# A change to a kernel

A Trainium2 kernel in Tile for eight cores. Each change is traced through the code before it is run; then its result is given, and at the end why.

## The reference

~~~python
import numpy as np
import jax
import jax.numpy as jnp
def _softmax(x, axis=-1):
    return jax.nn.softmax(x, axis=axis)
def _gelu(x):
    return jax.nn.gelu(x, approximate=True)
def _silu(x):
    return jax.nn.silu(x)
def _sigmoid(x):
    return jax.nn.sigmoid(x)
def _layernorm(x, axis=-1, eps=1e-05):
    m = jnp.mean(x, axis=axis, keepdims=True)
    v = jnp.var(x, axis=axis, keepdims=True)
    return (x - m) / jnp.sqrt(v + eps)
def _scatter_add(tgt, idx, src, axis=0):
    return tgt.at[idx].add(src)
def _segment_sum(src, seg, n):
    return jax.ops.segment_sum(src, seg, n)
kernel_name = 'mk_adaln_d1_jaxref_r8_a4953c'
def setup_float32(seed: int=0):
    np.random.seed(seed)
    _w = jnp.asarray
    def _L0_attn_setup():
        import jax, jax.numpy as jnp
        import numpy as np
        import math
        DIM_EMBD = 128
        N_HEADS = 16
        DIM_HEAD = DIM_EMBD // N_HEADS
        LAMBDA_INIT = 0.8
        EPS = 1e-05
        key = jax.random.key(0)
        ks = jax.random.split(key, 9)
        B, N = (2, 256)
        d2 = 2 * DIM_HEAD * N_HEADS
        xavier = lambda k, shp: jax.random.uniform(k, shp, jnp.float32, -1.0, 1.0) * math.sqrt(6.0 / (shp[0] + shp[1]))
        return {'X': jax.random.normal(ks[0], (B, N, DIM_EMBD), jnp.float32), 'W_q': xavier(ks[1], (d2, DIM_EMBD)), 'W_k': xavier(ks[2], (d2, DIM_EMBD)), 'W_v': xavier(ks[3], (d2, DIM_EMBD)), 'W_o': xavier(ks[4], (DIM_EMBD, d2)), 'lambda_q1': jax.random.normal(ks[5], (N_HEADS, DIM_HEAD), jnp.float32), 'lambda_k1': jax.random.normal(ks[6], (N_HEADS, DIM_HEAD), jnp.float32), 'lambda_q2': jax.random.normal(ks[7], (N_HEADS, DIM_HEAD), jnp.float32), 'lambda_k2': jax.random.normal(ks[8], (N_HEADS, DIM_HEAD), jnp.float32), 'rms_scale': jnp.ones((2 * DIM_HEAD,), jnp.float32)}
    _L0_attn_in = _L0_attn_setup()
    def _L0_ffn_setup():
        import jax, jax.numpy as jnp
        import numpy as np
        TOP_K = 2
        NUM_EXPERTS = 8
        B, T, H, F = (4, 256, 128, 512)
        key = jax.random.key(0)
        ks = jax.random.split(key, 6)
        s_in = 1.0 / np.sqrt(H)
        s_ff = 1.0 / np.sqrt(F)
        return {'x': jax.random.normal(ks[0], (B, T, H), dtype=jnp.float32), 'router_w': jax.random.normal(ks[1], (NUM_EXPERTS, H), dtype=jnp.float32) * s_in, 'router_b': jax.random.normal(ks[2], (NUM_EXPERTS,), dtype=jnp.float32) * 0.01, 'gate_w': jax.random.normal(ks[3], (NUM_EXPERTS, F, H), dtype=jnp.float32) * s_in, 'up_w': jax.random.normal(ks[4], (NUM_EXPERTS, F, H), dtype=jnp.float32) * s_in, 'down_w': jax.random.normal(ks[5], (NUM_EXPERTS, H, F), dtype=jnp.float32) * s_ff}
    _L0_ffn_in = _L0_ffn_setup()
    _L0_c = _w((lambda *s: np.random.randn(*s).astype(np.float32) * 0.05)(32, 128))
    _L0_wmod = _w((lambda *s: np.random.randn(*s).astype(np.float32) * 0.05)(128, 6 * 128) * 128 ** (-0.5))
    _d = {'L0_attn_X': _L0_attn_in['X'], 'L0_attn_W_q': _L0_attn_in['W_q'], 'L0_attn_W_k': _L0_attn_in['W_k'], 'L0_attn_W_v': _L0_attn_in['W_v'], 'L0_attn_W_o': _L0_attn_in['W_o'], 'L0_attn_lambda_q1': _L0_attn_in['lambda_q1'], 'L0_attn_lambda_k1': _L0_attn_in['lambda_k1'], 'L0_attn_lambda_q2': _L0_attn_in['lambda_q2'], 'L0_attn_lambda_k2': _L0_attn_in['lambda_k2'], 'L0_attn_rms_scale': _L0_attn_in['rms_scale'], 'L0_ffn_router_w': _L0_ffn_in['router_w'], 'L0_ffn_router_b': _L0_ffn_in['router_b'], 'L0_ffn_gate_w': _L0_ffn_in['gate_w'], 'L0_ffn_up_w': _L0_ffn_in['up_w'], 'L0_ffn_down_w': _L0_ffn_in['down_w'], 'L0_c': _L0_c, 'L0_wmod': _L0_wmod}
    _x0 = _d['L0_attn_X']
    _d['L0_attn_X'] = jax.random.normal(jax.random.fold_in(jax.random.key(0), 1), (32, 256, 128), dtype=_x0.dtype)
    del _x0
    return _d
def reference_float32(L0_attn_X, L0_attn_W_q, L0_attn_W_k, L0_attn_W_v, L0_attn_W_o, L0_attn_lambda_q1, L0_attn_lambda_k1, L0_attn_lambda_q2, L0_attn_lambda_k2, L0_attn_rms_scale, L0_ffn_router_w, L0_ffn_router_b, L0_ffn_gate_w, L0_ffn_up_w, L0_ffn_down_w, L0_c, L0_wmod):
    def _L0_attn_ref(X, W_q, W_k, W_v, W_o, lambda_q1, lambda_k1, lambda_q2, lambda_k2, rms_scale):
        import jax, jax.numpy as jnp
        import numpy as np
        import math
        DIM_EMBD = 128
        N_HEADS = 16
        DIM_HEAD = DIM_EMBD // N_HEADS
        LAMBDA_INIT = 0.8
        EPS = 1e-05
        B, N, _ = X.shape
        H, dh = (N_HEADS, DIM_HEAD)
        def split_heads(Y):
            return Y.reshape(B, N, H, 2 * dh).transpose(0, 2, 1, 3)
        Q = split_heads(X @ W_q.T)
        K = split_heads(X @ W_k.T)
        V = split_heads(X @ W_v.T)
        Q1, Q2 = (Q[..., :dh], Q[..., dh:])
        K1, K2 = (K[..., :dh], K[..., dh:])
        lam = jnp.exp(jnp.sum(lambda_q1 * lambda_k1, -1)) - jnp.exp(jnp.sum(lambda_q2 * lambda_k2, -1)) + LAMBDA_INIT
        lam = lam[None, :, None, None]
        scaling = 1.0 / math.sqrt(dh)
        causal = jnp.tril(jnp.ones((N, N), jnp.bool_))
        neg_inf = jnp.float32(-jnp.inf)
        A1 = jnp.einsum('bhqd,bhkd->bhqk', Q1, K1) * scaling
        A2 = jnp.einsum('bhqd,bhkd->bhqk', Q2, K2) * scaling
        A1 = jnp.where(causal, A1, neg_inf)
        A2 = jnp.where(causal, A2, neg_inf)
        attn = jax.nn.softmax(A1, -1) - lam * jax.nn.softmax(A2, -1)
        O = jnp.einsum('bhqk,bhkd->bhqd', attn, V)
        rms = jnp.sqrt(jnp.mean(O * O, -1, keepdims=True) + EPS)
        O = O / rms * rms_scale * (1.0 - LAMBDA_INIT)
        O = O.transpose(0, 2, 1, 3).reshape(B, N, H * 2 * dh)
        return O @ W_o.T
    def _L0_ffn_ref(x, router_w, router_b, gate_w, up_w, down_w):
        import jax, jax.numpy as jnp
        import numpy as np
        TOP_K = 2
        NUM_EXPERTS = 8
        B, T, H, F = (4, 256, 128, 512)
        logits = jnp.einsum('bth,eh->bte', x, router_w) + router_b
        topv, topi = jax.lax.top_k(logits, TOP_K)
        gates = jax.nn.softmax(topv, axis=-1)
        def body(acc, inputs):
            e, gw, uw, dw = inputs
            w = jnp.sum(gates * (topi == e), axis=-1)
            h = jax.nn.silu(jnp.einsum('bth,fh->btf', x, gw)) * jnp.einsum('bth,fh->btf', x, uw)
            y = jnp.einsum('btf,hf->bth', h, dw)
            return (acc + y * w[..., None], None)
        init = jnp.zeros_like(x)
        xs = (jnp.arange(NUM_EXPERTS), gate_w, up_w, down_w)
        out, _ = jax.lax.scan(body, init, xs)
        return out
    x = L0_attn_X
    mod = (_silu(L0_c) @ L0_wmod).reshape(L0_c.shape[0], 6, 1, -1)
    sa, ca, ga, sb, cb, gb = (mod[:, 0], mod[:, 1], mod[:, 2], mod[:, 3], mod[:, 4], mod[:, 5])
    ga = (2 * (ga >= 0) - 1) * jnp.maximum(jnp.abs(ga), 0.25)
    gb = (2 * (gb >= 0) - 1) * jnp.maximum(jnp.abs(gb), 0.25)
    h = _layernorm(x, axis=-1) * (1 + ca) + sa
    x = x + ga * _L0_attn_ref(h, L0_attn_W_q, L0_attn_W_k, L0_attn_W_v, L0_attn_W_o, L0_attn_lambda_q1, L0_attn_lambda_k1, L0_attn_lambda_q2, L0_attn_lambda_k2, L0_attn_rms_scale)
    h = _layernorm(x, axis=-1) * (1 + cb) + sb
    x = x + gb * _L0_ffn_ref(h, L0_ffn_router_w, L0_ffn_router_b, L0_ffn_gate_w, L0_ffn_up_w, L0_ffn_down_w)
    return x
_drawn_inputs = setup_float32
def setup_float32(seed=0):
    import zlib
    import numpy as np
    out = dict(_drawn_inputs(seed))
    spreads = {'L0_attn_rms_scale': (1.0, 0.6)}
    factors = {'L0_ffn_router_b': 22.641}
    for name, (base, spread) in spreads.items():
        noise = np.random.default_rng([zlib.crc32(name.encode()), seed]).standard_normal(out[name].shape)
        drawn = base * np.exp(spread * noise) if base else spread * noise
        out[name] = jnp.asarray(drawn.astype(out[name].dtype))
    for name, factor in factors.items():
        out[name] = (out[name] * factor).astype(out[name].dtype)
    return out
def setup_inputs():
    return {k: jnp.asarray(v).astype(jnp.bfloat16) for k, v in setup_float32(0).items()}
def reference(**inputs):
    out = reference_float32(**{k: v.astype(jnp.float32) for k, v in inputs.items()})
    return jax.tree.map(lambda v: v.astype(jnp.bfloat16), out)
~~~

## The kernel

This version passes the check below.

~~~python
import concourse.bass as bass
import concourse.tile as tile
from concourse import mybir
from concourse.masks import make_identity
F32 = mybir.dt.float32
BF16 = mybir.dt.bfloat16
ALU = mybir.AluOpType
AF = mybir.ActivationFunctionType
I32 = mybir.dt.int32
AX = mybir.AxisListType
def input_shard_spec():
    sh = ("core_a", "core_b", "hbm")
    return {
        "L0_attn_X": (sh, None, None),
        "L0_c": (sh, None),
    }
def kernel(tc, ins, outs):
    nc = tc.nc
    pe, dve, act, pool, sp = nc.tensor, nc.vector, nc.scalar, nc.gpsimd, nc.sync
    x_in = ins["L0_attn_X"]
    NT, NB, NE = 8, 4, 8
    with (
        tc.sbuf_pool(name="const", bufs=1) as cst,
        tc.sbuf_pool(name="work", bufs=2) as wk,
        tc.sbuf_pool(name="probs", bufs=2) as wp,
        tc.psum_pool(name="psc", bufs=2) as psc,
        tc.psum_pool(name="pac", bufs=1) as pac,
        tc.psum_pool(name="pgu", bufs=2) as pgu,
        tc.psum_pool(name="pms", bufs=1) as pms,
    ):
        def view(t, shape, dt):
            n = 1
            for d in shape[1:]:
                n *= d
            t = t[:] if dt == F32 else t[:].bitcast(dt)
            t = t[:shape[0], :n]
            if len(shape) == 3:
                t = t.rearrange("p (a b) -> p a b", b=shape[2])
            elif len(shape) == 4:
                t = t.rearrange("p (a b c) -> p a b c", b=shape[2], c=shape[3])
            return t
        def misc(shape, dt=F32):
            return view(pms.tile([128, 512], F32, name="ms", tag="ms"), shape, dt)
        def gbank(shape, dt=F32):
            return view(pgu.tile([128, 512], F32, name="gu", tag="gu"), shape, dt)
        def sbank():
            return psc.tile([128, 2, 512], F32, name="sc", tag="sc")
        x_sb = cst.tile([128, NT, 128], BF16, name="x_sb")
        xv = x_in.rearrange("b (s p) d -> p (b s) d", p=128)
        wraw = cst.tile([128, 6, 128], BF16, name="wraw")
        c_sb = cst.tile([4, 128], BF16, name="c_sb")
        wmod = cst.tile([128, 768], BF16, name="wmod")
        def wload(eng, i, n):
            eng.dma_start(out=wraw[:, 2 * i:2 * i + 2, :], in_=ins[n].rearrange("(a p) d -> p a d", p=128))
        act.dma_start(out=c_sb[:], in_=ins["L0_c"][:, :])
        sp.dma_start(out=x_sb[:, 0:2, :], in_=xv[:, 0:2, :])
        act.dma_start(out=wmod[:], in_=ins["L0_wmod"][:, :])
        wload(sp, 1, "L0_attn_W_k")
        wload(sp, 0, "L0_attn_W_q")
        wload(sp, 2, "L0_attn_W_v")
        sp.dma_start(out=x_sb[:, 2:8, :], in_=xv[:, 2:8, :])
        lam_raw = cst.tile([128, 4, 128], BF16, name="lam_raw")
        for i, n in enumerate(["lambda_q1", "lambda_k1", "lambda_q2", "lambda_k2"]):
            sp.dma_start(out=lam_raw[:, i, :], in_=ins["L0_attn_" + n].rearrange("h d -> (h d)").partition_broadcast(128))
        wo_raw = cst.tile([128, 256], BF16, name="wo_raw")
        sp.dma_start(out=wo_raw[:], in_=ins["L0_attn_W_o"][:, :])
        rms_bc = cst.tile([128, 16], BF16, name="rms_bc")
        sp.dma_start(out=rms_bc[:], in_=ins["L0_attn_rms_scale"][:].partition_broadcast(128))
        rb_bc = cst.tile([128, 8], BF16, name="rb_bc")
        sp.dma_start(out=rb_bc[:], in_=ins["L0_ffn_router_b"][:].partition_broadcast(128))
        rw_raw = cst.tile([8, 128], BF16, name="rw_raw")
        sp.dma_start(out=rw_raw[:], in_=ins["L0_ffn_router_w"][:, :])
        gT = cst.tile([128, 1, NE * 512], BF16, name="gT")
        uT = cst.tile([128, 1, NE * 512], BF16, name="uT")
        dT = cst.tile([128, 4, NE * 128], BF16, name="dT")
        sp.dma_start_transpose(out=gT[:], in_=ins["L0_ffn_gate_w"].rearrange("e f h -> (e f) h"))
        sp.dma_start_transpose(out=uT[:], in_=ins["L0_ffn_up_w"].rearrange("e f h -> (e f) h"))
        sp.dma_start_transpose(out=dT[:], in_=ins["L0_ffn_down_w"].rearrange("e h f -> (e h) f"))
        act.preload_act_table_set("natural_log_exp_and_others")
        gW = cst.tile([128, 2, 4, 512], BF16, name="gW")
        uW = cst.tile([128, 2, 4, 512], BF16, name="uW")
        dW = cst.tile([128, 8, 4, 128], BF16, name="dW")
        for b2 in range(2):
            for eh in range(2):
                dp = slice(64 * b2 + 32 * eh, 64 * b2 + 32 * eh + 32)
                for src, dst in ((gT, gW), (uT, uW)):
                    for m in range(2):
                        spn = slice(64 * m + 32 * b2, 64 * m + 32 * b2 + 32)
                        sp.dma_start(out=dst[dp, m].rearrange("p r f -> p (r f)"), in_=src[spn, 0, eh * 2048:(eh + 1) * 2048])
                dwv = dW[dp].rearrange("p (c m) r h -> p c m (r h)", m=2)
                for m in range(2):
                    spn = slice(64 * m + 32 * b2, 64 * m + 32 * b2 + 32)
                    sp.dma_start(out=dwv[:, :, m, :], in_=dT[spn, :, eh * 512:(eh + 1) * 512])
        ident = cst.tile([128, 128], BF16, name="ident")
        make_identity(nc, ident[:])
        epsb = cst.tile([128, 1], F32, name="epsb")
        dve.memset(epsb[:], 1e-5)
        maskq = cst.tile([128, 3], F32, name="maskq")
        idv = ident[:].rearrange("p (g r) -> p g r", r=32)
        for s in range(3):
            dve.tensor_reduce(out=maskq[:, s:s + 1], in_=idv[:, :, 1 + 8 * s:9 + 8 * s], axis=AX.XY, op=ALU.add)
        onec = cst.tile([128, 1], F32, name="onec")
        dve.tensor_reduce(out=onec[:], in_=idv[:, :, 0:1], axis=AX.XY, op=ALU.add)
        wqa = cst.tile([128, 12, 32], BF16, name="wqa")
        wka = cst.tile([128, 12, 32], BF16, name="wka")
        dve.memset(wka[:], 0.0)
        dve.memset(wqa[:], 0.0)
        wvT = cst.tile([128, 256], BF16, name="wvT")
        va = cst.tile([128, NT, 16, 17], BF16, name="va")
        pool.memset(va[:, :, :, 16], 1.0)
        mv1 = cst.tile([128, NT, 2], F32, name="mv1")
        rs1 = cst.tile([128, NT], F32, name="rs1")
        hT = cst.tile([128, NT * 128], BF16, name="hT")
        modT = cst.tile([128, 6, 4], F32, name="modT")
        def rstd_of(eng, out, var, scale=1.0):
            n = out.shape[-1]
            v = wk.tile([128, 32], F32, name="nv", tag="nv")[:, :n]
            y = wk.tile([128, 32], F32, name="ny", tag="ny")[:, :n]
            a = wk.tile([128, 32], F32, name="na", tag="na")[:, :n]
            eng.tensor_scalar(out=v, in0=var, scalar1=scale, scalar2=1e-5, op0=ALU.mult, op1=ALU.add)
            eng.tensor_scalar(out=y.bitcast(I32), in0=v.bitcast(I32), scalar1=-0.5, scalar2=1597463007.0, op0=ALU.mult, op1=ALU.add)
            for it in range(2):
                eng.tensor_tensor(out=a, in0=y, in1=y, op=ALU.mult)
                eng.scalar_tensor_tensor(out=a, in0=a, scalar=-0.5, in1=v, op0=ALU.mult, op1=ALU.mult)
                eng.scalar_tensor_tensor(out=out if it == 1 else y, in0=a, scalar=1.5, in1=y, op0=ALU.add, op1=ALU.mult)
        def ln1_stats(t0, t1):
            for t in range(t0, t1):
                st = wk.tile([128, 6], F32, name="st", tag="st")
                dve.bn_stats(out=st[:], in_=x_sb[:, t, :])
                dve.bn_aggr(out=mv1[:, t, :], in_=st[:])
            act.activation(out=rs1[:, t0:t1], in_=mv1[:, t0:t1, 1], func=AF.Ln, bias=epsb[:])
            act.activation(out=rs1[:, t0:t1], in_=rs1[:, t0:t1], func=AF.Exp, scale=-0.5)
        xh1 = {}
        def ln1_xh(b):
            xh1[b] = wk.tile([128, 2, 128], BF16, name="xha", tag="xha")
            for k in range(2):
                t = 2 * b + k
                dve.tensor_scalar(out=xh1[b][:, k, :], in0=x_sb[:, t, :], scalar1=mv1[:, t, 0:1], scalar2=rs1[:, t:t + 1],
                                  op0=ALU.subtract, op1=ALU.mult)
        def ln1_hT(b):
            pt = misc([128, 2, 128], BF16)
            for k in range(2):
                pe.transpose(pt[:, k, :], xh1[b][:, k, :], ident[:])
            dve.tensor_scalar(out=hT[:, b * 256:(b + 1) * 256], in0=pt[:].rearrange("p a d -> p (a d)"),
                              scalar1=modT[:, 1, b:b + 1], scalar2=modT[:, 0, b:b + 1], op0=ALU.mult, op1=ALU.add)
        pt = misc([128, 4], BF16)
        pe.transpose(pt, c_sb[:], ident[0:4, 0:4])
        cT = cst.tile([128, 4], F32, name="cT")
        dve.tensor_copy(out=cT[:], in_=pt)
        ec = cst.tile([128, 4], F32, name="ec")
        act.activation(out=ec[:], in_=cT[:], func=AF.Exp, scale=-1.0)
        dve.tensor_scalar(out=ec[:], in0=ec[:], scalar1=1.0, scalar2=None, op0=ALU.add)
        dve.reciprocal(out=ec[:], in_=ec[:])
        scT = cst.tile([128, 4], BF16, name="scT")
        dve.tensor_tensor(out=scT[:], in0=ec[:], in1=cT[:], op=ALU.mult)
        ln1_stats(0, 2)
        ln1_xh(0)
        def load_w(i):
            pt = gbank([128, 256], BF16)
            for a in range(2):
                pe.transpose(pt[:, a * 128:(a + 1) * 128], wraw[:, 2 * i + a, :], ident[:])
            if i < 2:
                dst = (wqa, wka)[i]
                act.copy(out=dst[:, 0:8, 1:25], in_=pt[:, 0:192].rearrange("p (g r) -> p g r", r=24))
                dve.tensor_copy(out=dst[:, 8:12, 1:17], in_=pt[:, 192:256].rearrange("p (g r) -> p g r", r=16))
            else:
                dve.tensor_copy(out=wvT[:], in_=pt[:])
        load_w(1)
        load_w(0)
        pm = misc([128, 6, 4])
        for j in range(6):
            pe.matmul(pm[:, j, :], lhsT=wmod[:, j * 128:(j + 1) * 128], rhs=scT[:], start=True, stop=True)
        dve.tensor_copy(out=modT[:], in_=pm[:])
        for j in (1, 4):
            dve.tensor_scalar(out=modT[:, j, :], in0=modT[:, j, :], scalar1=1.0, scalar2=None, op0=ALU.add)
        ln1_hT(0)
        kn = cst.tile([128, 3, NT * 128], BF16, name="kn")
        qm = cst.tile([128, 3, 3, NT * 128], BF16, name="qm")
        wq_f = wqa[:].rearrange("p g r -> p (g r)")
        wk_f = wka[:].rearrange("p g r -> p (g r)")
        last_q = [None]
        def qk(c, ts):
            n = ts.stop - ts.start
            pk = gbank([128, 2, n])
            pe.matmul(pk[:, 0], lhsT=wk_f[:, c * 128:(c + 1) * 128], rhs=hT[:, ts], start=True, stop=True)
            pe.matmul(pk[:, 1], lhsT=wq_f[:, c * 128:(c + 1) * 128], rhs=hT[:, ts], start=True, stop=True)
            act.activation(out=kn[:, c, ts], in_=pk[:, 0], func=AF.Identity, bias=onec[:])
            qs = wk.tile([128, 256], BF16, name="qs", tag="qs")
            dve.tensor_copy(out=qs[:, :n], in_=pk[:, 1])
            for s in range(3):
                last_q[0] = dve.tensor_scalar(out=qm[:, c, s, ts], in0=qs[:, :n], scalar1=maskq[:, s:s + 1], scalar2=None, op0=ALU.mult)
        def vproj(t):
            pv = gbank([128, 256])
            pe.matmul(pv[:], lhsT=hT[:, t * 128:(t + 1) * 128], rhs=wvT[:], start=True, stop=True)
            act.copy(out=va[:, t, :, 0:16], in_=pv[:].rearrange("p (h d) -> p h d", d=16))
        x2 = cst.tile([128, NT, 128], F32, name="x2")
        y_sb = cst.tile([128, NT, 128], BF16, name="y_sb")
        of_all = {}
        ss_all = cst.tile([128, NB, 2, 16], F32, name="ss_all")
        sm_scale = 1.0 / (8.0 ** 0.5)
        NS = (3, 3, 2)
        probs = {}
        def head_of(g, c, s):
            p = 12 * c + NS[c] * g + s
            return p // 2, p % 2
        per_g = [(c, s) for c in range(3) for s in range(NS[c])]
        banks = ([[(g,) + cs for cs in per_g[4 * j:4 * j + 4]] for j in range(2) for g in range(4)],
                 [[(g,) + cs for cs in per_g[2 * j:2 * j + 2]] for j in range(4) for g in range(4)])
        def scores(b, qt):
            pb = wp.tile([128, 32, 1 + qt, 128], BF16, name="pb%d" % qt, tag="pb%d" % qt)
            probs[b, qt] = pb
            q0 = b * 256
            qs = slice(q0 + 128 * qt, q0 + 128 * qt + 128)
            n = 4 // (1 + qt)
            for j in range(0, len(banks[qt]), 2):
                ps = sbank()[:].rearrange("p a (n k q) -> p a n k q", k=1 + qt, q=128)
                for k in range(n):
                    for a in range(2):
                        g, c, s = banks[qt][j + a][k]
                        r = slice(32 * g, 32 * g + 32)
                        for kb in range(1 + qt):
                            pe.matmul(ps[:, a, k, kb, :], lhsT=kn[r, c, q0 + 128 * kb:q0 + 128 * kb + 128], rhs=qm[r, c, s, qs],
                                      start=True, stop=True)
                o = n * j
                act.activation(out=pb[:, o:o + 2 * n], in_=ps.rearrange("p a n k q -> p (a n) k q"), func=AF.Exp, scale=sm_scale)
                dg = pb[:, o:o + 2 * n, qt, :]
                pool.affine_select(out=dg, in_=dg, pattern=[[0, 2 * n], [1, 128]], compare_op=ALU.is_ge,
                                   fill=0.0, base=0, channel_multiplier=-1)
                yield
        def av(b, qt):
            pb = probs[b, qt]
            pairs = [x for bank in banks[qt] for x in bank]
            rc = wk.tile([128, 2, 16], F32, name="rc", tag="rc")
            o1 = wk.tile([128, 2, 16, 16], F32, name="o1", tag="o1")
            for i in range(2):
                ac = view(pac.tile([128, 512], F32, name="ac", tag="ac"), [128, 16, 17], F32)
                for o, (g, c, s) in enumerate(pairs):
                    h, i2 = head_of(g, c, s)
                    if i2 != i:
                        continue
                    for kb in range(1 + qt):
                        pe.matmul(ac[:, h, :], lhsT=pb[:, o, kb, :], rhs=va[:, 2 * b + kb, h, :], start=(kb == 0), stop=(kb == qt))
                dve.reciprocal(out=rc[:, i], in_=ac[:, :, 16])
                if i == 1:
                    dve.tensor_tensor(out=rc[:, 1], in0=rc[:, 1], in1=consts[1][:], op=ALU.mult)
                dve.tensor_tensor(out=o1[:, i], in0=ac[:, :, 0:16], in1=rc[:, i].unsqueeze(2).to_broadcast([128, 16, 16]), op=ALU.mult)
                yield
            if qt == 0:
                of_all[b] = wk.tile([128, 2, 16, 16], F32, name="of", tag="of")
            of = of_all[b][:, qt]
            pool.tensor_tensor(out=of, in0=o1[:, 0], in1=o1[:, 1], op=ALU.add)
            sq = wk.tile([128, 16, 16], F32, name="sq", tag="sq")
            pool.tensor_tensor(out=sq[:], in0=of, in1=of, op=ALU.mult)
            dve.tensor_reduce(out=ss_all[:, b, qt], in_=sq[:], axis=AX.X, op=ALU.add)
            yield
        consts = []
        routed = {}
        def post(b, qs):
            n, q0 = len(qs), qs[0]
            qsl = slice(q0, q0 + n)
            ss = ss_all[:, b, qsl].rearrange("p t h -> p (t h)")
            rstd_of(dve, ss, ss, 1.0 / 16)
            ob = wk.tile([128, n, 16, 16], BF16, name="ob", tag="ob%d" % n)
            dve.tensor_tensor(out=ob[:], in0=of_all[b][:, qsl], in1=ss_all[:, b, qsl].unsqueeze(3).to_broadcast([128, n, 16, 16]), op=ALU.mult)
            obf = ob[:].rearrange("p t h d -> p (t h d)")
            yield
            pt = misc([128, 2 * n, 128], BF16)
            for a in range(2 * n):
                pe.transpose(pt[:, a, :], obf[:, a * 128:(a + 1) * 128], ident[:])
            oT = wk.tile([128, 2 * n, 128], BF16, name="oT", tag="oT%d" % n)
            dve.tensor_copy(out=oT[:], in_=pt)
            yield
            pa = misc([128, n, 128])
            for k in range(n):
                for a in range(2):
                    pe.matmul(pa[:, k, :], lhsT=oT[:, 2 * k + a, :], rhs=consts[2][:, b, a, :], start=(a == 0), stop=False)
                pe.matmul(pa[:, k, :], lhsT=ident[:], rhs=x_sb[:, 2 * b + q0 + k, :], start=False, stop=True)
            act.copy(out=x2[:, 2 * b + q0:2 * b + q0 + n, :], in_=pa)
            mv = wk.tile([128, n, 2], F32, name="mv", tag="mv%d" % n)
            for k in range(n):
                st = wk.tile([128, 6], F32, name="st", tag="st")
                dve.bn_stats(out=st[:], in_=pa[:, k, :])
                dve.bn_aggr(out=mv[:, k, :], in_=st[:])
            rs = wk.tile([128, n], F32, name="rs", tag="rs%d" % n)
            rstd_of(dve, rs[:], mv[:, :, 1])
            yield
            xh = wk.tile([128, n, 128], BF16, name="xh", tag="xh%d" % n)
            pt = misc([128, n, 128], BF16)
            for k in range(n):
                dve.tensor_scalar(out=xh[:, k, :], in0=x2[:, 2 * b + q0 + k, :], scalar1=mv[:, k, 0:1], scalar2=rs[:, k:k + 1],
                                  op0=ALU.subtract, op1=ALU.mult)
                pe.transpose(pt[:, k, :], xh[:, k, :], ident[:])
            xl = consts[7][b % 2]
            for m in range(2):
                r = slice(64 * m, 64 * m + 64)
                dve.tensor_scalar(out=xl[r, qsl, m, :], in0=pt[r], scalar1=modT[r, 4, b:b + 1],
                                  scalar2=modT[r, 3, b:b + 1], op0=ALU.mult, op1=ALU.add)
            yield
            pr = misc([128, n, 8])
            for k in range(n):
                for m in range(2):
                    pe.matmul(pr[:, k, :], lhsT=xl[:, q0 + k, m, :], rhs=consts[3][:], start=(m == 0), stop=(m == 1))
            lg = wk.tile([128, n, 8], F32, name="lg", tag="lg%d" % n)
            dve.tensor_tensor(out=lg[:], in0=pr[:], in1=rb_bc[:].unsqueeze(1).to_broadcast([128, n, 8]), op=ALU.add)
            mx = wk.tile([128, n, 8], F32, name="mx", tag="mx%d" % n)
            ix = wk.tile([128, n, 8], mybir.dt.uint32, name="ix", tag="ix%d" % n)
            for k in range(n):
                dve.max(out=mx[:, k, :], in_=lg[:, k, :])
                dve.max_index(out=ix[:, k, :], in_max=mx[:, k, :], in_values=lg[:, k, :])
            eb = wk.tile([128, n, 2], F32, name="eb", tag="eb%d" % n)
            dve.tensor_copy(out=eb[:], in_=ix[:, :, 0:2])
            rt = wk.tile([128, n, 2, 32], BF16, name="rt", tag="rt%d" % n)
            dve.tensor_tensor(out=rt[:], in0=consts[4][:].unsqueeze(1).unsqueeze(1).to_broadcast([128, n, 2, 32]),
                              in1=eb[:].unsqueeze(3).to_broadcast([128, n, 2, 32]), op=ALU.mult)
            yield
            ptg = misc([128, 3, n, 32])
            pe.matmul(ptg[:, 0], lhsT=consts[6][:, 0], rhs=rt[:, :, 0, :], start=True, stop=True)
            pe.matmul(ptg[:, 1], lhsT=consts[6][:, 0], rhs=rt[:, :, 1, :], start=True, stop=True)
            for j in range(2):
                pe.matmul(ptg[:, 2], lhsT=consts[6][:, 1 + j], rhs=rt[:, :, j, :], start=(j == 0), stop=(j == 1))
            tags = wk.tile([128, 3, n, 32], mybir.dt.uint16, name="tags", tag="tags%d" % n, bufs=3)
            dve.tensor_scalar(out=tags[:], in0=ptg[:], scalar1=consts[5][:], scalar2=None, op0=ALU.add)
            gw = wk.tile([128, n, 2], F32, name="gw", tag="gw%d" % n, bufs=3)
            ed = wk.tile([128, n], F32, name="ed", tag="ed%d" % n)
            dve.tensor_tensor(out=ed[:], in0=mx[:, :, 1], in1=mx[:, :, 0], op=ALU.subtract)
            act.activation(out=ed[:], in_=ed[:], func=AF.Exp)
            dve.tensor_scalar(out=gw[:, :, 0], in0=ed[:], scalar1=1.0, scalar2=2.0, op0=ALU.add, op1=ALU.mult)
            dve.reciprocal(out=gw[:, :, 0], in_=gw[:, :, 0])
            dve.tensor_tensor(out=gw[:, :, 1], in0=ed[:], in1=gw[:, :, 0], op=ALU.mult)
            for k in range(n):
                routed[b, q0 + k] = xl, tags[:, :, k, :], gw[:, k, :]
            yield
        def ffn(b, q):
            xl, tags, gw = routed[b, q]
            hh = wk.tile([128, 8, 2, 64], BF16, name="hh", tag="hh")
            for k in range(2):
                for hf in range(2):
                    fs = slice(256 * hf, 256 * hf + 256)
                    gu = gbank([128, 2, 256])
                    for j, w in enumerate((gW, uW)):
                        for m in range(2):
                            pe.matmul_sparse(gu[:, j, :], lhsT=xl[:, q, m, :], tags=tags[:, k, :], rhs=w[:, m, :, fs],
                                             start=(m == 0), stop=(m == 1))
                    eg = wk.tile([128, 256], F32, name="eg", tag="eg")
                    act.activation(out=eg[:], in_=gu[:, 0, :], func=AF.Tanh, scale=0.5)
                    sg = wk.tile([128, 256], F32, name="sg", tag="sg")
                    dve.scalar_tensor_tensor(out=sg[:], in0=eg[:], scalar=1.0, in1=gu[:, 0, :], op0=ALU.add, op1=ALU.mult)
                    dve.scalar_tensor_tensor(out=hh[:, 4 * hf:4 * hf + 4, k, :], in0=sg[:].rearrange("p (m f) -> p m f", f=64),
                                             scalar=gw[:, k:k + 1], in1=gu[:, 1, :].rearrange("p (m f) -> p m f", f=64),
                                             op0=ALU.mult, op1=ALU.mult)
                    yield
            yield from down(b, q, hh, tags)
        def ffn_of(b, q):
            yield from ffn(b, q)
        def down(b, q, hh, tags):
            t = 2 * b + q
            hT2 = wk.tile([128, 8, 128], BF16, name="hT2", tag="hT2")
            ph = misc([128, 8, 128], BF16)
            for m in range(8):
                pe.transpose(ph[:, m, :], hh[:, m].rearrange("p a b -> p (a b)"), ident[:])
            act.copy(out=hT2[:, 0:4, :], in_=ph[:, 0:4, :])
            dve.tensor_copy(out=hT2[:, 4:8, :], in_=ph[:, 4:8, :])
            yield
            py = misc([128, 128])
            for m in range(8):
                pe.matmul_sparse(py[:], lhsT=hT2[:, m, :], tags=tags[:, 2, :], rhs=dW[:, m], start=(m == 0), stop=(m == 7))
            tf = wk.tile([128, 128], F32, name="tf", tag="tf")
            dve.tensor_tensor(out=tf[:], in0=py[:], in1=consts[0][:, 1, b, :], op=ALU.mult)
            pool.tensor_tensor(out=y_sb[:, t, :], in0=tf[:], in1=x2[:, t, :], op=ALU.add)
            yield
        def qkv_units(b):
            ln1_xh(b)
            ln1_hT(b)
            yield
            for c in range(3):
                qk(c, slice(256 * b, 256 * b + 256))
                yield
                if c < 2:
                    vproj(2 * b + c)
                    yield
        def weave(front, n_front, back, n_back, start=0):
            done = 0
            for i in range(n_front):
                next(front, None)
                want = n_back * max(0, i + 1 - start) // (n_front - start)
                while done < want:
                    next(back, None)
                    done += 1
            for _ in front:
                pass
            for _ in back:
                pass
        qk(0, slice(0, 256))
        last0 = last_q[0]
        qk(1, slice(0, 256))
        qk(2, slice(0, 256))
        def late_constants():
            scTb = cst.tile([128, 4, 128], BF16, name="scTb")
            dve.tensor_copy(out=scTb[:], in_=scT[:].unsqueeze(2).to_broadcast([128, 4, 128]))
            gbc = cst.tile([128, 2, 4, 128], F32, name="gbc")
            for gi, j in ((0, 2), (1, 5)):
                pgv = misc([128, 4, 128])
                for b in range(4):
                    pe.matmul(pgv[:, b, :], lhsT=scTb[:, b, :], rhs=wmod[:, j * 128:(j + 1) * 128], start=True, stop=True)
                ta = wk.tile([128, 2, 16, 16], F32, name="o1", tag="o1")[:].rearrange("p a b c -> p (a b c)").rearrange("p (b d) -> p b d", d=128)
                tb = wk.tile([128, 2, 16, 16], F32, name="o1", tag="o1")[:].rearrange("p a b c -> p (a b c)").rearrange("p (b d) -> p b d", d=128)
                act.activation(out=ta, in_=pgv, func=AF.Abs, scale=2.0)
                dve.tensor_scalar(out=tb, in0=pgv, scalar1=0.0, scalar2=0.5, op0=ALU.is_ge, op1=ALU.subtract)
                dve.scalar_tensor_tensor(out=gbc[:, gi], in0=ta, scalar=0.5, in1=tb, op0=ALU.max, op1=ALU.mult)
            lp = cst.tile([128, 2, 16, 8], F32, name="lp")
            lrv = lam_raw[:].rearrange("p (i k) (h d) -> p i k h d", k=2, d=8)
            dve.tensor_tensor(out=lp[:], in0=lrv[:, :, 0], in1=lrv[:, :, 1], op=ALU.mult)
            ls = cst.tile([128, 2, 16], F32, name="ls")
            dve.tensor_reduce(out=ls[:], in_=lp[:], axis=AX.X, op=ALU.add)
            le = cst.tile([128, 2, 16], F32, name="le")
            act.activation(out=le[:], in_=ls[:], func=AF.Exp)
            nlam = cst.tile([128, 16], F32, name="nlam")
            dve.scalar_tensor_tensor(out=nlam[:], in0=le[:, 1], scalar=-0.8, in1=le[:, 0], op0=ALU.add, op1=ALU.subtract)
            rms2 = cst.tile([128, 16], F32, name="rms2")
            dve.tensor_scalar(out=rms2[:], in0=rms_bc[:], scalar1=0.2, scalar2=None, op0=ALU.mult)
            wo_s = cst.tile([128, 16, 16], BF16, name="wo_s")
            dve.tensor_tensor(out=wo_s[:], in0=wo_raw[:].rearrange("p (h d) -> p h d", d=16),
                              in1=rms2[:].unsqueeze(1).to_broadcast([128, 16, 16]), op=ALU.mult)
            woT = cst.tile([128, NB, 2, 128], BF16, name="woT")
            pt = misc([128, 2, 128], BF16)
            wo_f = wo_s[:].rearrange("p h d -> p (h d)")
            for a in range(2):
                pe.transpose(pt[:, a, :], wo_f[:, a * 128:(a + 1) * 128], ident[:])
            for b in range(NB):
                dve.tensor_tensor(out=woT[:, b], in0=pt[:], in1=gbc[:, 0, b, :].unsqueeze(1).to_broadcast([128, 2, 128]), op=ALU.mult)
            pt = misc([128, 8], BF16)
            pe.transpose(pt[:], rw_raw[:], ident[0:8, 0:8])
            rwT = cst.tile([128, 8], BF16, name="rwT")
            dve.tensor_copy(out=rwT[:], in_=pt[:])
            pk4 = cst.tile([128, 32, 4], BF16, name="pk4")
            for i in range(4):
                dve.memset(pk4[:, :, i], float(16 ** i))
            pool.affine_select(out=pk4[:], in_=pk4[:], pattern=[[-4, 32], [-1, 4]], compare_op=ALU.is_equal, fill=0.0,
                               base=127, channel_multiplier=-1)
            pack = cst.tile([128, 32], BF16, name="pack")
            with nc.allow_low_precision(reason="one non-zero power of two per sum"):
                dve.tensor_reduce(out=pack[:], in_=pk4[:], axis=AX.X, op=ALU.add)
            tagc = cst.tile([128, 1], F32, name="tagc")
            for b2 in range(4):
                dve.memset(tagc[32 * b2:32 * b2 + 32, :], float(8 * (b2 % 2) * 0x1111))
            onesh = cst.tile([128, 3, 128], BF16, name="onesh")
            dve.memset(onesh[:, 0], 1.0)
            dve.memset(onesh[:, 1:3], 0.0)
            dve.memset(onesh[:, 1, 0:64], 1.0)
            dve.memset(onesh[:, 2, 64:128], 1.0)
            xlh = [cst.tile([128, 2, 2, 128], BF16, name="xlh%d" % i) for i in range(2)]
            for xx in xlh:
                dve.memset(xx[:], 0.0)
            return gbc, nlam, woT, rwT, pack, tagc, onesh, xlh
        def late():
            with tc.issue_after(last0.ins):
                consts.extend(late_constants())
            yield
        def one(f, *a):
            f(*a)
            yield
        def startup():
            load_w(2)
            vproj(0)
            vproj(1)
            yield
            ln1_stats(2, 8)
            yield
        T = 17.0
        plan = []
        def at(gen, *times):
            plan.append((gen, list(times)))
        def spread(t0, dt, n):
            return [t0 + dt * k for k in range(n)]
        at(startup(), 1.0, 1.5)
        at(late(), 5.0)
        for b in range(1, NB):
            at(qkv_units(b), *spread((2.0, 7.0, 12.0)[b - 1], 0.8, 6))
        POST = (0.0, 2.6, 4.2, 7.4, 9.4, 11.6)
        for b in range(NB):
            sb = b * T
            dt = T / 12
            at(scores(b, 0), *spread(sb, dt, 4))
            at(scores(b, 1), *spread(sb + 4 * dt, dt, 8))
            at(av(b, 0), *spread(sb + 4 * dt + 2.0, 1.5, 3))
            at(av(b, 1), *spread(sb + T + 0.5, 1.5, 3))
            if b < NB - 1:
                p0 = sb + T + 5.5
                at(post(b, (0, 1)), *[p0 + x for x in POST])
                f0 = p0 + 13.0
                ft = (f0, f0 + 4.0)
            else:
                ft = []
                for q, p0 in ((0, sb + 4 * dt + 6.5), (1, sb + T + 5.5)):
                    at(post(b, (q,)), *[p0 + 0.8 * x for x in POST])
                    ft.append(p0 + 10.5)
            for q in range(2):
                at(ffn_of(b, q), *(spread(ft[q], 1.0, 4) + [ft[q] + 5.0, ft[q] + 6.0]))
        events = sorted((t, i) for i, (_, times) in enumerate(plan) for t in times)
        for _, i in events:
            next(plan[i][0], None)
        for gen, _ in plan:
            for _ in gen:
                pass
        every = cst.tile([128, 8, NT * 128], BF16, name="every")
        yf = y_sb[:].rearrange("p t d -> p (t d)")
        with tc.collective(replica_groups=[list(range(8))], shared_outs=[every[:]], sems=1) as cc:
            (recv,) = cc.sems
            cc.remote_dma_broadcast_einops(every[:], yf, remote_sem=recv, repeat="R p f -> S p R f")
            cc.wait_inc(recv, 16, acquire=[every[:]])
        ov = outs[0].rearrange("(r b) (s p) d -> p r (b s) d", r=8, p=128)
        for r in range(8):
            sp.dma_start(out=ov[:, r], in_=every[:, r, :].rearrange("p (t d) -> p t d", d=128))
~~~

## The check

Each version is built for the chip and then run in the instruction-level simulator with its race detector on. The run must end, and the outputs must be finite and agree with the reference within bounds. A version can fail by a data race, a semaphore race, a deadlock, NaN or inf, wrong values, a read of memory that it has not written, or a refusal by the build. The simulator fills memory that was never written with NaN and refuses most reads of bytes that still belong to an earlier tile. Tile gives a tile its slot at its first write; tiles of one tag take their slots in the order in which the code first writes them, while other ready work may be reordered; a deadlock over slots is found when the kernel is built.

## Change 1, to the kernel above

~~~diff
--- before.py
+++ after.py
@@ -70,39 +70,33 @@
         sp.dma_start(out=rb_bc[:], in_=ins["L0_ffn_router_b"][:].partition_broadcast(128))
         rw_raw = cst.tile([8, 128], BF16, name="rw_raw")
         sp.dma_start(out=rw_raw[:], in_=ins["L0_ffn_router_w"][:, :])
-        gT = cst.tile([128, 1, NE * 512], BF16, name="gT")
-        uT = cst.tile([128, 1, NE * 512], BF16, name="uT")
-        dT = cst.tile([128, 4, NE * 128], BF16, name="dT")
-        sp.dma_start_transpose(out=gT[:], in_=ins["L0_ffn_gate_w"].rearrange("e f h -> (e f) h"))
-        sp.dma_start_transpose(out=uT[:], in_=ins["L0_ffn_up_w"].rearrange("e f h -> (e f) h"))
-        sp.dma_start_transpose(out=dT[:], in_=ins["L0_ffn_down_w"].rearrange("e h f -> (e h) f"))
+        guT = wp.tile([128, 2, 2, 4, 512], BF16, name="guT", tag="pb1")
+        dT = wp.tile([128, 4, 2, 512], BF16, name="dT", tag="pb0")
+        sp.dma_start_transpose(out=dT[:].rearrange("p c e f -> p c (e f)"), in_=ins["L0_ffn_down_w"].rearrange("e h f -> (e h) f"))
+        for j, n in enumerate(("gate", "up")):
+            sp.dma_start_transpose(out=guT[:, j].rearrange("p e r f -> p (e r f)").unsqueeze(1),
+                                   in_=ins["L0_ffn_%s_w" % n].rearrange("e f h -> (e f) h"))
         act.preload_act_table_set("natural_log_exp_and_others")
-        gW = cst.tile([128, 2, 4, 512], BF16, name="gW")
-        uW = cst.tile([128, 2, 4, 512], BF16, name="uW")
+        guW = cst.tile([128, 2, 2, 4, 512], BF16, name="guW")
         dW = cst.tile([128, 8, 4, 128], BF16, name="dW")
         for b2 in range(2):
             for eh in range(2):
                 dp = slice(64 * b2 + 32 * eh, 64 * b2 + 32 * eh + 32)
-                for src, dst in ((gT, gW), (uT, uW)):
-                    for m in range(2):
-                        spn = slice(64 * m + 32 * b2, 64 * m + 32 * b2 + 32)
-                        sp.dma_start(out=dst[dp, m].rearrange("p r f -> p (r f)"), in_=src[spn, 0, eh * 2048:(eh + 1) * 2048])
                 dwv = dW[dp].rearrange("p (c m) r h -> p c m (r h)", m=2)
                 for m in range(2):
                     spn = slice(64 * m + 32 * b2, 64 * m + 32 * b2 + 32)
-                    sp.dma_start(out=dwv[:, :, m, :], in_=dT[spn, :, eh * 512:(eh + 1) * 512])
+                    sp.dma_start(out=dwv[:, :, m, :], in_=dT[spn, :, eh, :])
+                    sp.dma_start(out=guW[dp, m].rearrange("p j r f -> p j (r f)"), in_=guT[spn, :, eh].rearrange("p j r f -> p j (r f)"))
         ident = cst.tile([128, 128], BF16, name="ident")
         make_identity(nc, ident[:])
         epsb = cst.tile([128, 1], F32, name="epsb")
         dve.memset(epsb[:], 1e-5)
-        maskq = cst.tile([128, 3], F32, name="maskq")
-        idv = ident[:].rearrange("p (g r) -> p g r", r=32)
-        for s in range(3):
-            dve.tensor_reduce(out=maskq[:, s:s + 1], in_=idv[:, :, 1 + 8 * s:9 + 8 * s], axis=AX.XY, op=ALU.add)
+        maskq = cst.tile([128, 12], F32, name="maskq")
+        dve.tensor_reduce(out=maskq[:], in_=ident[:, 1:97].rearrange("p (j d) -> p j d", d=8), axis=AX.X, op=ALU.add)
         onec = cst.tile([128, 1], F32, name="onec")
-        dve.tensor_reduce(out=onec[:], in_=idv[:, :, 0:1], axis=AX.XY, op=ALU.add)
-        wqa = cst.tile([128, 12, 32], BF16, name="wqa")
-        wka = cst.tile([128, 12, 32], BF16, name="wka")
+        dve.tensor_copy(out=onec[:], in_=ident[:, 0:1])
+        wqa = cst.tile([128, 3, 128], BF16, name="wqa")
+        wka = cst.tile([128, 3, 128], BF16, name="wka")
         dve.memset(wka[:], 0.0)
         dve.memset(wqa[:], 0.0)
         wvT = cst.tile([128, 256], BF16, name="wvT")
@@ -161,8 +155,8 @@
                 pe.transpose(pt[:, a * 128:(a + 1) * 128], wraw[:, 2 * i + a, :], ident[:])
             if i < 2:
                 dst = (wqa, wka)[i]
-                act.copy(out=dst[:, 0:8, 1:25], in_=pt[:, 0:192].rearrange("p (g r) -> p g r", r=24))
-                dve.tensor_copy(out=dst[:, 8:12, 1:17], in_=pt[:, 192:256].rearrange("p (g r) -> p g r", r=16))
+                act.copy(out=dst[:, 0:2, 1:97], in_=pt[:, 0:192].rearrange("p (c r) -> p c r", r=96))
+                dve.tensor_copy(out=dst[:, 2, 1:65], in_=pt[:, 192:256])
             else:
                 dve.tensor_copy(out=wvT[:], in_=pt[:])
         load_w(1)
@@ -175,20 +169,35 @@
             dve.tensor_scalar(out=modT[:, j, :], in0=modT[:, j, :], scalar1=1.0, scalar2=None, op0=ALU.add)
         ln1_hT(0)
         kn = cst.tile([128, 3, NT * 128], BF16, name="kn")
-        qm = cst.tile([128, 3, 3, NT * 128], BF16, name="qm")
-        wq_f = wqa[:].rearrange("p g r -> p (g r)")
-        wk_f = wka[:].rearrange("p g r -> p (g r)")
+        qz = [cst.tile([128, 32, 256], BF16, name="qz%d" % i) for i in range(2)]
+        pool.memset(qz[1][:].rearrange("p a b -> p (a b)").bitcast(F32), 0.0)
         last_q = [None]
-        def qk(c, ts):
-            n = ts.stop - ts.start
-            pk = gbank([128, 2, n])
-            pe.matmul(pk[:, 0], lhsT=wk_f[:, c * 128:(c + 1) * 128], rhs=hT[:, ts], start=True, stop=True)
-            pe.matmul(pk[:, 1], lhsT=wq_f[:, c * 128:(c + 1) * 128], rhs=hT[:, ts], start=True, stop=True)
+        qst = {}
+        def qk(b, c):
+            ts = slice(256 * b, 256 * b + 256)
+            pk = gbank([128, 2, 256])
+            pe.matmul(pk[:, 0], lhsT=wka[:, c], rhs=hT[:, ts], start=True, stop=True)
+            pe.matmul(pk[:, 1], lhsT=wqa[:, c], rhs=hT[:, ts], start=True, stop=True)
             act.activation(out=kn[:, c, ts], in_=pk[:, 0], func=AF.Identity, bias=onec[:])
-            qs = wk.tile([128, 256], BF16, name="qs", tag="qs")
-            dve.tensor_copy(out=qs[:, :n], in_=pk[:, 1])
-            for s in range(3):
-                last_q[0] = dve.tensor_scalar(out=qm[:, c, s, ts], in0=qs[:, :n], scalar1=maskq[:, s:s + 1], scalar2=None, op0=ALU.mult)
+            if c == 0:
+                qst[b] = wk.tile([128, 3, 256], BF16, name="qs", tag="qs")
+            dve.tensor_copy(out=qst[b][:, c], in_=pk[:, 1])
+        def q_slots(b):
+            q, z = qst[b], qz[b % 2]
+            for j in range(12):
+                r = slice(1 + 8 * j, 9 + 8 * j)
+                n = 3 if j < 8 else 2
+                sp.dma_start(out=z[r, j:j + 12 * (n - 1) + 1:12, :], in_=q[r, 0:n, :])
+        def q_slots0(c):
+            q, z = qst[0], qz[0]
+            for j in range(12 if c < 2 else 8):
+                o, i = z[:, 12 * c + j], q[:, c]
+                if j % 4 == 2:
+                    pool.tensor_scalar(out=o, in0=i, scalar1=maskq[:, j:j + 1], scalar2=None, op0=ALU.mult)
+                elif j % 4 == 3:
+                    act.activation(out=o, in_=i, func=AF.Copy, scale=maskq[:, j:j + 1])
+                else:
+                    last_q[0] = dve.tensor_scalar(out=o, in0=i, scalar1=maskq[:, j:j + 1], scalar2=None, op0=ALU.mult)
         def vproj(t):
             pv = gbank([128, 256])
             pe.matmul(pv[:], lhsT=hT[:, t * 128:(t + 1) * 128], rhs=wvT[:], start=True, stop=True)
@@ -198,48 +207,40 @@
         of_all = {}
         ss_all = cst.tile([128, NB, 2, 16], F32, name="ss_all")
         sm_scale = 1.0 / (8.0 ** 0.5)
-        NS = (3, 3, 2)
         probs = {}
-        def head_of(g, c, s):
-            p = 12 * c + NS[c] * g + s
-            return p // 2, p % 2
-        per_g = [(c, s) for c in range(3) for s in range(NS[c])]
-        banks = ([[(g,) + cs for cs in per_g[4 * j:4 * j + 4]] for j in range(2) for g in range(4)],
-                 [[(g,) + cs for cs in per_g[2 * j:2 * j + 2]] for j in range(4) for g in range(4)])
         def scores(b, qt):
-            pb = wp.tile([128, 32, 1 + qt, 128], BF16, name="pb%d" % qt, tag="pb%d" % qt)
+            shape = [128, 32, 128] if qt == 0 else [128, 2, 32, 128]
+            pb = wp.tile(shape, BF16, name="pb%d" % qt, tag="pb%d" % qt)
             probs[b, qt] = pb
+            z = qz[b % 2]
             q0 = b * 256
-            qs = slice(q0 + 128 * qt, q0 + 128 * qt + 128)
-            n = 4 // (1 + qt)
-            for j in range(0, len(banks[qt]), 2):
-                ps = sbank()[:].rearrange("p a (n k q) -> p a n k q", k=1 + qt, q=128)
-                for k in range(n):
-                    for a in range(2):
-                        g, c, s = banks[qt][j + a][k]
-                        r = slice(32 * g, 32 * g + 32)
-                        for kb in range(1 + qt):
-                            pe.matmul(ps[:, a, k, kb, :], lhsT=kn[r, c, q0 + 128 * kb:q0 + 128 * kb + 128], rhs=qm[r, c, s, qs],
-                                      start=True, stop=True)
-                o = n * j
-                act.activation(out=pb[:, o:o + 2 * n], in_=ps.rearrange("p a n k q -> p (a n) k q"), func=AF.Exp, scale=sm_scale)
-                dg = pb[:, o:o + 2 * n, qt, :]
-                pool.affine_select(out=dg, in_=dg, pattern=[[0, 2 * n], [1, 128]], compare_op=ALU.is_ge,
+            n = 4 if qt else 8
+            for o in range(0, 32, n):
+                ps = sbank()
+                for a in range(2):
+                    oa, kb = (o, a) if qt else (o + 4 * a, 0)
+                    c = oa // 12
+                    pe.matmul(ps[:, a, :].rearrange("p (n q) -> p n q", q=128), lhsT=kn[:, c, q0 + 128 * kb:q0 + 128 * kb + 128],
+                              rhs=z[:, oa:oa + 4, 128 * qt:128 * qt + 128], start=True, stop=True)
+                if qt:
+                    dst, dg = pb[:, :, o:o + 4, :], pb[:, 1, o:o + 4, :]
+                else:
+                    dst = dg = pb[:, o:o + 8, :]
+                act.activation(out=dst.rearrange("p k n q -> p k (n q)") if qt else dst.rearrange("p (a n) q -> p a (n q)", a=2),
+                               in_=ps[:], func=AF.Exp, scale=sm_scale)
+                pool.affine_select(out=dg, in_=dg, pattern=[[0, n], [1, 128]], compare_op=ALU.is_ge,
                                    fill=0.0, base=0, channel_multiplier=-1)
                 yield
         def av(b, qt):
             pb = probs[b, qt]
-            pairs = [x for bank in banks[qt] for x in bank]
             rc = wk.tile([128, 2, 16], F32, name="rc", tag="rc")
             o1 = wk.tile([128, 2, 16, 16], F32, name="o1", tag="o1")
             for i in range(2):
                 ac = view(pac.tile([128, 512], F32, name="ac", tag="ac"), [128, 16, 17], F32)
-                for o, (g, c, s) in enumerate(pairs):
-                    h, i2 = head_of(g, c, s)
-                    if i2 != i:
-                        continue
+                for h in range(16):
                     for kb in range(1 + qt):
-                        pe.matmul(ac[:, h, :], lhsT=pb[:, o, kb, :], rhs=va[:, 2 * b + kb, h, :], start=(kb == 0), stop=(kb == qt))
+                        p = pb[:, kb, 2 * h + i, :] if qt else pb[:, 2 * h + i, :]
+                        pe.matmul(ac[:, h, :], lhsT=p, rhs=va[:, 2 * b + kb, h, :], start=(kb == 0), stop=(kb == qt))
                 dve.reciprocal(out=rc[:, i], in_=ac[:, :, 16])
                 if i == 1:
                     dve.tensor_tensor(out=rc[:, 1], in0=rc[:, 1], in1=consts[1][:], op=ALU.mult)
@@ -337,9 +338,9 @@
                 for hf in range(2):
                     fs = slice(256 * hf, 256 * hf + 256)
                     gu = gbank([128, 2, 256])
-                    for j, w in enumerate((gW, uW)):
+                    for j in range(2):
                         for m in range(2):
-                            pe.matmul_sparse(gu[:, j, :], lhsT=xl[:, q, m, :], tags=tags[:, k, :], rhs=w[:, m, :, fs],
+                            pe.matmul_sparse(gu[:, j, :], lhsT=xl[:, q, m, :], tags=tags[:, k, :], rhs=guW[:, m, j, :, fs],
                                              start=(m == 0), stop=(m == 1))
                     eg = wk.tile([128, 256], F32, name="eg", tag="eg")
                     act.activation(out=eg[:], in_=gu[:, 0, :], func=AF.Tanh, scale=0.5)
@@ -373,7 +374,9 @@
             ln1_hT(b)
             yield
             for c in range(3):
-                qk(c, slice(256 * b, 256 * b + 256))
+                qk(b, c)
+                if c == 2:
+                    q_slots(b)
                 yield
                 if c < 2:
                     vproj(2 * b + c)
@@ -390,10 +393,11 @@
                 pass
             for _ in back:
                 pass
-        qk(0, slice(0, 256))
-        last0 = last_q[0]
-        qk(1, slice(0, 256))
-        qk(2, slice(0, 256))
+        for c in range(3):
+            qk(0, c)
+            q_slots0(c)
+            if c == 0:
+                last0 = last_q[0]
         def late_constants():
             scTb = cst.tile([128, 4, 128], BF16, name="scTb")
             dve.tensor_copy(out=scTb[:], in_=scT[:].unsqueeze(2).to_broadcast([128, 4, 128]))
~~~

### Trace

1. Diff in order.
 - Staging: `gT`, `uT`, `dT` leave `cst`; `guT` takes tag `pb1` and `dT` tag `pb0` in `wp`. `gW` and `uW` become `guW`.
 - `maskq` becomes [128,12], `onec` a column copy, `wqa`/`wka` [128,3,128]; `load_w` destinations follow.
 - `qm` is replaced by two tiles `qz[0]`, `qz[1]`, each [128,32,256]; `qk`, `q_slots` and `q_slots0` are new or rewritten. `qs` grows to three chunks.
 - `scores` and `av` use slot 2h+i, with full 128-row contractions into both halves of `sbank`.
 - The ffn operand is `guW[:, m, j, :, fs]`.
 - `qkv_units` calls `q_slots(b)` after its third `qk`; the startup calls `q_slots0(c)`.

2. Staging sizes. `guT` is 2·2·4·512·2 = 16384 bytes, and `pb1` is 2·32·128·2 = 16384. `dT` is 4·2·512·2 = 8192, and `pb0` is 32·128·2 = 8192. `guT[:, j]` flattened gives 4096 columns, matching 8 experts × 512. `guT[spn, :, eh]` is [32,2,4,512], and `guW[dp, m]` is [32,2,4,512], so the copy keeps j, r and f. `dT[spn, :, eh, :]` covers columns eh·512 to eh·512+511, the earlier slice. The data are equal.

3. Can the borrowed slots deadlock? With bufs 2, `guT` takes one `pb1` slot, `pb1` of batch 0 the other, and batch 1 needs the slot of `guT`, freed after the `guW` copies. Those copies wait for the transposes on the same sp stream, and for nothing from batch 1. Batch 2 waits for `av(0, 1)`, which precedes it in the plan. `pb0` behaves alike. No cycle appears.

4. Mask and weight layout. `ident[:, 1:97]` split into 12 groups of 8 gives `maskq[p, j]` = 1 for p in 1+8j to 8+8j. `load_w` puts feature 96c+r at column 1+r of chunk c; chunk 2 holds 192 to 255 in columns 1 to 64. Pair 12c+j is features 8(12c+j) to +7, which is 2h+i, as `av` expects with `2 * h + i`. `onec` adds 1 only at row 0 of `kn`, where every q slot must be zero.

5. Is every byte of `qz` written before it is read? `q_slots0` runs j over 12, 12 and 8 with full 128-partition outputs, so slots 0–11, 12–23 and 24–31 are all written; non-selected rows become q·0, which is zero. `qz[1]` is cleared by `pool.memset` over 4096 fp32 words. `q_slots(b)` then writes for j=0 slots 0, 12, 24; for j=7 slots 7, 19, 31; for j=11 slots 11, 23. The row ranges are fixed per slot, so a later batch replaces precisely the nonzero rows. No stale rows or NaN come from this.

6. Engines and shapes in `scores`. For qt=1, o=12: oa=12, c=1, `rhs` is [128,4,128], 512 columns, one bank per a. For qt=0, o=8: a=0 gives oa=8, c=0; a=1 gives oa=12, c=1. Four-slot groups never straddle a chunk, since 12 is a multiple of 4. `dst` is [128,2,512] in both cases, equal to `ps`. The Pool operations touch SBUF only. The ACT copy takes a [128,1] scale, which the Trainium skill's ScalarE page allows as a per-partition pointer operand.

7. Space. Removed: 3·8192 of staging and 18432 of `qm`. Added: 32768 of `qz` and 2·1024 of `qs`. The total shrinks by about 8 KB, so no refusal follows.

8. `qm` had columns for all eight tiles, one region per batch. `qz[b % 2]` holds one batch at a time. Is each batch's q read by `scores` before a later `q_slots` overwrites it in the code order? The order is set by `events`, from times that the diff does not change.
 - `qkv_units(b)` yields: normalisation, `qk` 0, `vproj`, `qk` 1, `vproj`, then `qk` 2 with `q_slots(b)`. The sixth `next` therefore issues `q_slots(b)`.
 - Sixth times: b=1 at 2.0+4.0 = 6.0; b=2 at 7.0+4.0 = 11.0; b=3 at 12.0+4.0 = 16.0.

9. Batch 0 with `dt` = 17/12 = 1.417: `scores(0, 0)` runs at 0, 1.42, 2.83, 4.25. `scores(0, 1)` runs at 5.67, 7.08, 8.50, 9.92, 11.33, 12.75, 14.17, 15.58. At 11.0 `q_slots(2)` writes `qz[0]`. The trips at 11.33 and later, o=16, 20, 24, 28, then read batch 2's queries against `kn` columns of batch 0. Slots 16 to 31 are heads 8 to 15 of the second query tile.

10. Batch 1: `scores(1, 0)` begins at 17.0. `q_slots(1)` wrote `qz[1]` at 6.0, and `q_slots(3)` overwrites it at 16.0. So every trip of `scores(1, 0)` and `scores(1, 1)` multiplies batch 3's queries with batch 1's keys. Batch 2 at 34 and batch 3 at 51 find their own queries, since no later batch writes.

11. Does anything restore the order? Tile's dependencies follow issue order: `q_slots(3)` waits for earlier reads of `qz[1]`, of which there are none, and the later `scores(1, ·)` matmuls wait for its DMAs. These are properly ordered accesses, so there is no race, only the wrong batch. `q_slots(2)` likewise waits for the 9.92 trip and precedes the 11.33 trip. No second copy of batch 1's q goes to the matmul; `qst[1]` is not read again.

12. Size of the effect. The softmax still normalises through the ones column of `va`, and the masked scores are finite. The attention of batch 1 is entirely computed from another batch's queries, and half the heads of a tile of batch 0. Its output passes the RMS norm, `W_o` and a gate of at least 0.25, then moves the second layer norm, the router and the experts. The bounds are not printed, but a wrong attention map over a whole batch is a structural error.

13. Weighing: staging, layouts, coverage, slots and space close. The reuse of `qz` ahead of its readers is certain on every schedule, because it is fixed by the plan. The forecast is finite but wrong values.

Verdict before the run: it gives wrong values (chance of passing: 4 in 100).

### Result

The version gave wrong values.

~~~text
AssertionError: relative error 4.997723e-02 > 2e-2
assert 0.049977234771745926 < 0.02
~~~

## Trying a fix

Steps 8 to 10 found this fault: `q_slots(2)` and `q_slots(3)` replace `qz[0]` and `qz[1]` before `scores(0, 1)` finishes and before batch 1 is scored, which explains 4.997723e-02 against 2e-2. Each refill must follow the last scores trip of batch b-2.

~~~diff
--- before.py
+++ after.py
@@ -231,4 +231,6 @@
                 pool.affine_select(out=dg, in_=dg, pattern=[[0, n], [1, 128]], compare_op=ALU.is_ge,
                                    fill=0.0, base=0, channel_multiplier=-1)
+                if qt and o == 28 and b + 2 < NB:
+                    q_slots(b + 2)
                 yield
         def av(b, qt):
@@ -376,5 +378,5 @@
             for c in range(3):
                 qk(b, c)
-                if c == 2:
+                if b == 1 and c == 2:
                     q_slots(b)
                 yield
~~~

The refills of batches 2 and 3 move to 15.58 and 32.58, after the last matmuls on their buffers, after `qst[2]` and `qst[3]` are filled, and before 34 and 51. `q_slots(1)` stays early, so `qst[3]` can take the slot of `qst[1]`. No tile grows. The remaining risk is a second numerical fault hidden by the first; layouts and zero rows check out, so a pass is likely. Chance of passing: 92 in 100.

The patched version passed the check.

The pass confirms that moving the refills of batches 2 and 3 behind the last `scores` trip of batch b-2 cures the fault; the patched version was not run on a chip. Staging, masks and slots are kept. Only the early refill of those two batches is given up. An `at(one(q_slots, b), ...)` entry in the plan between that trip and `scores(b, 0)`, in place of the call in `scores`, should also serve by the same reading. The two hunks were not tested separately.

## Why change 1 failed

The rule that decides the case comes from the code: a buffer may be refilled only after the last reader of its old contents in issue order. Tile orders accesses as issued, so it keeps a refill that is written too early, and there is no race to report. Before the change, `qm` had columns for every batch, so no batch's queries could replace another's. A chip would be harmed too, since the program itself computes this.

The trace in hindsight. Steps 8 to 10 decided it: the sixth `next` of `qkv_units` at 11.0 and 16.0 against the `scores` trips at 11.33 and 17.0. Recounting the times, slots 16 to 31, the 16384- and 8192-byte tiles, the net saving of about 8 KB (the items of step 7 give 8192 bytes; the wider `maskq` takes 36 of them before padding) and the 4096 memset words gives the trace's figures. The result settles the doubt of step 12, whose bounds were not printed: the limit is 2e-2. How the error divides between the two batches was not run. No second fault showed, and the patched version keeps the staging, mask and slot layout that steps 2 to 7 closed, so those hold in the simulator.

To carry over. When a per-batch buffer becomes a two-way rotation such as `qz[b % 2]`, list the issue time of each refill against the last read of that slot by the batch it replaces, since Tile keeps the written order even when it is wrong.
